# A change to a kernel

A Trainium2 kernel in raw Bass. Each change is traced through the code before it is run; then its result is given, and at the end why.

## The inputs

The reference program's inputs, by name, type and shape:

~~~text
x: float32 [12500, 128]
src: int32 [400000]
dst: int32 [400000]
edge_attr_64: float32 [400000, 64]
L0_gnn_W: float32 [128, 128]
L0_gnn_a_left: float32 [16, 8]
L0_gnn_a_right: float32 [16, 8]
L0_gnn_bias: float32 [128]
L1_gnn_Wq: float32 [128, 128]
L1_gnn_bq: float32 [128]
L1_gnn_Wk: float32 [128, 128]
L1_gnn_bk: float32 [128]
L1_gnn_Wv: float32 [128, 128]
L1_gnn_bv: float32 [128]
L1_gnn_We: float32 [64, 128]
L1_gnn_Wskip: float32 [128, 128]
L1_gnn_bskip: float32 [128]
L1_gnn_g1: float32 [128]
L1_gnn_b1: float32 [128]
L1_gnn_g2: float32 [128]
L1_gnn_b2: float32 [128]
L1_gnn_Wf1: float32 [128, 512]
L1_gnn_bf1: float32 [512]
L1_gnn_Wf2: float32 [512, 128]
L1_gnn_bf2: float32 [128]
~~~

## The kernel

This version passes the check below. Parts that the changes do not touch are left out, as marked.

~~~python
from contextlib import ExitStack
import concourse.bass as bass
from concourse import mybir
F32 = mybir.dt.float32
BF16 = mybir.dt.bfloat16
I32 = mybir.dt.int32
WORDS = 4
ALU = mybir.AluOpType
ACT = mybir.ActivationFunctionType
AX = mybir.AxisListType
P = 128
NODES, EDGES, D, H, ED, FF = 12500, 400000, 128, 8, 64, 512
# ... lines 13 to 19 left out
NPAD = BLOCKS * P
FLAG_TILES = 25
HC = C + 1
ROW0 = H * HC + H
AGG = H * HC
# ... lines 25 to 30 left out
PARTS = 3
FAR = 2.0 ** 100
NBLK = 3
EPS_LN = 1e-5
assert UNITS % RING == 0 and BLOCKS % NBLK == 0
def has(j, d, total):
    return 0 <= j + d < total if isinstance(j, int) else True
def staggered(eng, lead, lag, step, total=UNITS, ring=RING, head=0):
    head = head or ring
    for s in range(-lead, head):
        step(s, s % ring)
    with eng.Fori(head, total - 2 * ring + 1, ring) as base:
        for p in range(ring):
            step(base + p, p)
    for s in range(total - ring, total + lag):
        step(s, s % ring)
def laps(j, p, ring, n):
    if isinstance(j, int):
        return n * (j // ring + 1)
    return (j - p) * (n // ring) + n if n % ring == 0 else ((j - p) * n) // ring + n
def over_ring(eng, total, ring, step):
    for p in range(ring):
        step(p, p)
    with eng.Fori(ring, total - 2 * ring + 1, ring) as base:
        for p in range(ring):
            step(base + p, p)
    for p in range(ring):
        step(total - ring + p, p)
def gate(eng, passed):
    eng.sem_inc(passed, 1)
class Store:
    def __init__(self, nc, ctx, whole):
        self.nc, self.ctx, self.whole, self.counted = nc, ctx, whole, []
    def sb(self, name, shape, dt=F32):
        return self.ctx.enter_context(self.nc.sbuf_tensor(name, shape, dt))
    def ps(self, name, shape, dt=F32):
        return self.ctx.enter_context(self.nc.psum_tensor(name, shape, dt))
    def sem(self, name):
        self.counted.append(self.ctx.enter_context(self.nc.semaphore(name)))
        return self.counted[-1]
    def dma_sem(self, name):
        return self.whole.enter_context(self.nc.semaphore(name))
    def ring_sems(self, name, n):
        return [self.dma_sem(f"{name}{i}") for i in range(n)]
    def over(self):
        with self.nc.Block() as block:
            @block.sync
            def _(sp):
                for sem in self.counted:
                    sp.sem_clear(sem)
class Names:
    pass
def constants(nc, st, k):
# ... lines 84 to 90 left out
    with nc.Block() as block:
        @block.gpsimd
        def _(pool):
            nc.gpsimd.iota(iota_i[:, :], pattern=[[1, P]], base=0, channel_multiplier=0).then_inc(iota_s, 1)
            nc.gpsimd.iota(part_i[:, :], pattern=[[0, 1]], base=0, channel_multiplier=1).then_inc(iota_s, 1)
            nc.gpsimd.iota(unit_i[:, :], pattern=[[1, UNITS]], base=0, channel_multiplier=0).then_inc(iota_s, 1)
        @block.vector
        def _(dve):
# ... lines 99 to 111 left out
        def _(sp):
            n = 0
            for dst, src in k.loads:
                sp.dma_start(dst, src).then_inc(k.loaded, 16)
                n += 16
            sp.wait_ge(k.loaded, n)
def unit_tables(nc, st, k, a):
# ... lines 119 to 131 left out
    step = st.sem("u_step")
# ... lines 133 to 135 left out
    with nc.Block() as block:
        @block.sync
        def _(sp):
            sp.dma_start(last_i[:, :], a["last_dst"].to_broadcast([BLOCKS, GROUPS])).then_inc(last_in, 16)
        @block.vector
        def _(dve):
# ... lines 142 to 174 left out
        def _(pe):
            pe.wait_ge(begun_s, 1)
            for i in range(2):
                nc.tensor.matmul(pb[i][:, :], k.ones[0:BLOCKS, :], begun[:, i * half:(i + 1) * half],
                                 start=True, stop=True).then_inc(counted, 1)
            pe.wait_ge(met_s, 1)
            for i in range(2):
                nc.tensor.matmul(pm[i][:, :], k.ones[0:BLOCKS, :], met[:, i * (GPAD // 2):(i + 1) * (GPAD // 2)],
                                 start=True, stop=True).then_inc(counted, 1)
class RunFlags:
# ... lines 185 to 201 left out
    def on_vector(self, dve):
        nc = self.nc
        dve.wait_ge(self.come, 32)
        nc.vector.tensor_tensor(self.flag[:, :], self.here[:, :], self.prev[:, :], ALU.not_equal).then_inc(self.made, 1)
        dve.wait_ge(self.made, 1)
        nc.vector.tensor_scalar(self.neg[:, :], self.flag[:, :], -3.0e38, None, ALU.mult).then_inc(self.made, 1)
class NodeCodes:
# ... lines 209 to 217 left out
    def on_vector(self, dve):
# ... lines 219 to 235 left out
    def on_scalar(self, act):
        act.wait_ge(self.made, 12)
        act.dma_start(self.to.rearrange("b r c -> b (r c)"), self.rows[:, :, :, :].rearrange("b r a c -> b (r a c)")).then_inc(self.out, 16)
class EdgeCodes:
# ... lines 240 to 256 left out
    def on_vector(self, dve):
# ... lines 258 to 274 left out
    def on_scalar(self, act):
# ... lines 276 to 288 left out
    def stored(self, act):
        act.wait_ge(self.out, 16 * EDGE_ROWS)
class Split:
    def __init__(self, nc, st, name, shape):
        self.nc = nc
        self.left = [st.sb(f"{name}_left{i}", shape) for i in range(2)]
        self.part_done = [st.sem(f"{name}_part{i}") for i in range(2)]
        self.left_done = [st.sem(f"{name}_leftd{i}") for i in range(2)]
    def on_vector(self, dve, j, value, part, done):
        nc = self.nc
        for i in range(PARTS):
            last = nc.vector.tensor_copy(part(i), value)
            if i == PARTS - 1:
                last.then_inc(done, 1)
                return
            last.then_inc(self.part_done[i], 1)
            dve.wait_ge(self.part_done[i], j + 1)
            left = self.left[i]
            nc.vector.tensor_tensor(left[tuple(slice(None) for _ in left.shape)], value, part(i), ALU.subtract).then_inc(self.left_done[i], 1)
            dve.wait_ge(self.left_done[i], j + 1)
            value = left[tuple(slice(None) for _ in left.shape)]
def project0(nc, st, k, a, table0, tgt0, neg_rows, node_codes):
# ... lines 311 to 316 left out
    split = Split(nc, st, "p_split", [P, 3, H])
    pw = st.ps("p_pw", [P, 2 * H])
    pp = [st.ps(f"p_pp{i}", [P, 3, D + 2 * H]) for i in range(NBLK)]
    w_ready, w_mm = st.sem("p_w_ready"), st.sem("p_w_mm")
    x_in = st.ring_sems("p_x_in", NBLK)
    mm_done, res_done, copied = st.sem("p_mm_done"), st.sem("p_res_done"), st.sem("p_copied")
    ones_set = st.sem("p_ones_set")
    stored = st.ring_sems("p_stored", NBLK)
    steps = BLOCKS // 3
# ... lines 326 to 328 left out
    with nc.Block() as block:
        @block.sync
        def _(sp):
            def step(j, p):
                if has(j, -NBLK, steps):
                    sp.wait_ge(mm_done, j - NBLK + 1)
                sp.dma_start(xt[:, p, :], xs[bass.ds(j, 1), :, :].rearrange("o p c -> (o p) c")).then_inc(x_in[p], 16)
            over_ring(sp, steps, NBLK, step)
        @block.gpsimd
        def _(pool):
            flags.on_pool(pool)
        @block.tensor
        def _(pe):
            nc.tensor.matmul(pw[:, :], k.w0t[:, :], k.att0[:, :], start=True, stop=True).then_inc(w_mm, 1)
            pe.wait_ge(w_ready, 2)
            def step(j, p):
                if has(j, -NBLK, steps):
                    pe.wait_ge(res_done, j - NBLK + 1)
                pe.wait_ge(x_in[p], laps(j, p, NBLK, 16))
                for b in range(3):
                    last = nc.tensor.matmul(pp[p][:, b, :], xt[:, p, b * P:(b + 1) * P], wcat[:, :], start=True, stop=True)
                last.then_inc(mm_done, 1)
            over_ring(pe, steps, NBLK, step)
        @block.vector
        def _(dve):
            nc.vector.tensor_copy(wcat[:, 0:D], k.w0[:, :]).then_inc(w_ready, 1)
            dve.wait_ge(w_mm, 1)
# ... lines 356 to 361 left out
            def step(j, p):
                if has(j, -NBLK, steps):
                    dve.wait_ge(stored[p], laps(j - NBLK, p, NBLK, 32))
                dve.wait_ge(mm_done, j + 1)
                for b in range(3):
                    nc.vector.tensor_copy(res[:, p, b, 0:AGG].rearrange("p (h c) -> p h c", c=HC)[:, :, 0:C],
                                          pp[p][:, b, 0:D].rearrange("p (h c) -> p h c", c=C)).then_inc(copied, 1)
                nc.vector.tensor_copy(res[:, p, :, AGG:], pp[p][:, :, D:D + H]).then_inc(copied, 1)
                split.on_vector(dve, j, pp[p][:, :, D + H:], lambda i: parts[:, p, :, i, :], res_done)
            over_ring(dve, steps, NBLK, step)
        @block.scalar
        def _(act):
            nodes.on_scalar(act)
            def step(j, p):
                act.wait_ge(res_done, j + 1)
                act.wait_ge(copied, 4 * j + 4)
                act.dma_start(t0[bass.ds(j, 1), :, :, :].rearrange("o p b c -> (o p) b c"), res[:, p, :, :]).then_inc(stored[p], 16)
                act.dma_start(t1[bass.ds(j, 1), :, :, :].rearrange("o p b c -> (o p) b c"), parts[:, p, :, :, :].rearrange("p b i h -> p b (i h)")).then_inc(stored[p], 16)
            over_ring(act, steps, NBLK, step)
            for p in range(NBLK):
                act.wait_ge(stored[p], laps(steps - NBLK + p, p, NBLK, 32))
            act.wait_ge(nodes.out, 16)
def rows_of(table, b):
    return table.rearrange("(b p) c -> b p c", p=P)[bass.ds(b, 1), :, :].rearrange("o p c -> (o p) c")
def layer_buffers(nc, st, u, name, sum_banks):
# ... lines 387 to 395 left out
    u.p_sum = [st.ps(f"{name}_p_sum{i}", [P, H, HC]) for i in range(sum_banks)]
    u.cols_in = st.ring_sems(name + "_cols_in", RING)
    u.stored = st.ring_sems(name + "_stored", RING)
# ... lines 399 to 401 left out
    u.acc_done, u.sp_passed = st.sem(name + "_acc_done"), st.sem(name + "_sp_passed")
def unit_registers(nc, sp, k, regs, j):
    sp.load(regs, k.ureg[0:1, bass.ds(j, 1), :].rearrange("a o c -> a (o c)"))
    return (sp.snap(regs[0], min_val=0, max_val=GROUPS - 1), sp.snap(regs[1], min_val=0, max_val=BLOCKS - 1),
            sp.snap(regs[2], min_val=0, max_val=BLOCKS - 1))
def store_sums(nc, sp, u, j, p, blk, agg):
    sp.wait_ge(u.acc_done, j + 1)
    gate(sp, u.sp_passed)
    if has(j, -1, UNITS):
        q = (p - 1) % RING
        sp.wait_ge(u.stored[q], laps(j - 1, q, RING, 16))
        gate(sp, u.sp_passed)
    sp.dma_start(rows_of(agg, blk), u.acc[:, p, :, :].rearrange("p h c -> p (h c)")).then_inc(u.stored[p], 16)
def store_last_sums(nc, sp, k, u, agg):
# ... lines 416 to 418 left out
    for p in range(RING):
        sp.wait_ge(u.stored[p], laps(UNITS - RING + p, p, RING, 16))
def load_targets(nc, sp, a, u, j, p, grp):
    if has(j, -RING, UNITS):
        sp.wait_ge(u.rel_done, j - RING + 1)
        gate(sp, u.sp_passed)
    sp.dma_start(u.cols[:, p, :], a["dst_cols"][bass.ds(grp, 1), :, :].rearrange("o p c -> (o p) c")).then_inc(u.cols_in[p], 16)
class Gather:
    def __init__(self, nc, st, k, a, name, table, width):
# ... lines 428 to 432 left out
        self.gathered = st.ring_sems(name + "_gathered", RING)
        self.indexed, self.landed, self.passed = (st.sem(name + n) for n in ("_indexed", "_landed", "_pool_passed"))
        self.loaded, self.free = (nc.gpsimd.alloc_register(name + n) for n in ("_loaded", "_free"))
# ... lines 436 to 441 left out
    def on_pool(self, pool, units_read):
# ... lines 443 to 445 left out
        def step(g, p):
            slot, half, before = p % RING, p // RING, (p - 1) % RING
            if slot == 0:
                pool.wait_ge(self.indexed, laps(g, 0, RING, RING) // RING if isinstance(g, int) else g // RING + 1)
                gate(pool, self.passed)
            if has(g, -RING, GPAD):
                pool.wait_ge(units_read, pool.snap(self.free, min_val=1, max_val=UNITS))
                gate(pool, self.passed)
            for t in range(TILES):
# ... lines 455 to 458 left out
                if t == 0 and has(g, 1 - RING, GPAD):
                    pool.load(self.loaded, self.k.free_at[0:1, bass.ds(g + 1, 1)])
                    pool.reg_alu(self.free, self.loaded, 1, ALU.max)
            if has(g, -1, GPAD):
                pool.wait_ge(self.gathered[before], laps(g - 1, before, RING, 16 * TILES))
                gate(pool, self.landed)
            if slot == 0 and has(g, RING, GPAD):
                self.copy_index(g + RING, 1 - half)
        over_ring(pool, GPAD, PACK, step)
# ... lines 468 to 475 left out
    def wait_landed(self, dve):
        dve.wait_ge(self.landed, dve.snap(self.need, min_val=1, max_val=GROUPS))
        gate(dve, self.passed)
def unit_scalars(nc, act, k, u, j, p, last_use):
    if has(j, -RING, UNITS):
        act.wait_ge(last_use, j - RING + 1)
    nc.scalar.copy(u.unit[:, p, :], k.ucol[:, bass.ds(j, 1), :].rearrange("p o c -> p (o c)")).then_inc(u.ucol_in, 1)
def place_edges(nc, dve, u, j, p):
    dve.wait_ge(u.cols_in[p], laps(j, p, RING, 16))
    dve.wait_ge(u.ucol_in, j + 1)
    nc.vector.tensor_scalar(u.rel[:, p, :], u.cols[:, p, :], u.unit[:, p, 0:1], None, ALU.subtract).then_inc(u.rel_done, 1)
# ... lines 487 to 492 left out
        last = nc.vector.tensor_scalar(u.hot[:, p, t, :], k.iota_b[:, :], u.rel[:, p, t:t + 1], None, ALU.is_equal)
    last.then_inc(u.hot_done, 1)
def copy_hot(nc, act, u, j, p):
# ... lines 496 to 498 left out
    nc.scalar.copy(u.hot_f[:, p, :, :], u.hot[:, p, :, :]).then_inc(u.hot_f_done, 1)
# ... lines 500 to 504 left out
        last = nc.tensor.transpose(u.p_hot[:, t, :], u.hot[:, p, t, :], k.ident_b[:, :])
    last.then_inc(u.hot_mm, 1)
def copy_hot_t(nc, act, u, j, p, last_use):
# ... lines 508 to 510 left out
    nc.scalar.copy(u.hot_t[:, p, :, :], u.p_hot[:, :, :]).then_inc(u.hot_t_done, 1)
# ... lines 512 to 518 left out
        last = nc.tensor.matmul(u.p_sum[p % banks][:, :, :].rearrange("p h c -> p (h c)"), u.hot_f[:, p, t, :],
                                u.wgt[:, p, t, :, :].rearrange("p h c -> p (h c)"), start=(t == 0), stop=(t == TILES - 1))
    last.then_inc(u.sum_mm, 1)
def gat_layer(nc, st, k, a, table0, tgt0, agg0, edge_codes):
    u = Names()
    layer_buffers(nc, st, u, "g", 2)
    tblk = st.sb("g_tblk", [P, RING, PARTS, H], BF16)
    score = st.sb("g_score", [P, RING, TILES * H])
    leak = st.sb("g_leak", [P, RING, TILES, H])
    p_tgt = [st.ps(f"g_p_tgt{i}", [P, TILES, H]) for i in range(2)]
    p_w = [st.ps(f"g_p_w{i}", [P, TILES, H]) for i in range(2)]
    tblk_in = st.ring_sems("g_tblk_in", RING)
# ... lines 531 to 536 left out
    with nc.Block() as block:
        @block.sync
        def _(sp):
            def step(j, p):
                grp, blk, old = unit_registers(nc, sp, k, regs, j)
                load_targets(nc, sp, a, u, j, p, grp)
                if has(j, -RING, UNITS):
                    sp.wait_ge(tgt_mm, j - RING + 1)
                    gate(sp, u.sp_passed)
                sp.dma_start(tblk[:, p, :, :].rearrange("p i h -> p (i h)"), rows_of(tgt0, blk)).then_inc(tblk_in[p], 16)
                if has(j, -RING, UNITS):
                    store_sums(nc, sp, u, j - RING, p, old, agg0)
            gather.load(sp)
            over_ring(sp, UNITS, RING, step)
            store_last_sums(nc, sp, k, u, agg0)
        @block.gpsimd
        def _(pool):
            gather.on_pool(pool, u.wgt_done)
        @block.vector
        def _(dve):
            codes.on_vector(dve)
            nc.vector.memset(u.acc[:, RING - 1, :, :], 0.0).then_inc(zeroed, 1)
            dve.wait_ge(zeroed, 1)
            def step(s, p):
                if has(s, 3, UNITS):
                    place_edges(nc, dve, u, s + 3, (p + 3) % RING)
                if has(s, 1, UNITS):
# ... lines 564 to 568 left out
                    nc.vector.tensor_tensor(score[:, q, :].rearrange("p (t h) -> p t h", h=H), here, p_tgt[q % 2][:, :, :], ALU.add).then_inc(score_done, 1)
                if has(s, -1, UNITS):
                    j, q = s - 1, (p - 1) % RING
                    dve.wait_ge(u.sum_mm, j + 1)
                    if has(j, -RING, UNITS):
                        dve.wait_ge(u.stored[q], laps(j - RING, q, RING, 16))
                    if has(j, -1, UNITS):
                        dve.wait_ge(u.acc_done, j)
                    nc.vector.scalar_tensor_tensor(
                        out=u.acc[:, q, :, :].rearrange("p h c -> p (h c)"), in0=u.acc[:, (q - 1) % RING, :, :].rearrange("p h c -> p (h c)"),
                        scalar=u.unit[:, q, 1:2], in1=u.p_sum[q % 2][:, :, :].rearrange("p h c -> p (h c)"),
                        op0=ALU.mult, op1=ALU.add).then_inc(u.acc_done, 1)
                if has(s, 3, UNITS):
                    make_hot(nc, dve, k, u, s + 3, (p + 3) % RING)
                if has(s, 1, UNITS):
                    j, q = s + 1, (p + 1) % RING
                    dve.wait_ge(score_done, j + 1)
                    nc.vector.scalar_tensor_tensor(
                        out=leak[:, q, :, :].rearrange("p t h -> p (t h)"), in0=score[:, q, :], scalar=0.2,
                        in1=score[:, q, :], op0=ALU.mult, op1=ALU.max).then_inc(leak_done, 1)
                if has(s, 0, UNITS):
# ... lines 590 to 593 left out
                    nc.vector.tensor_tensor(
                        u.wgt[:, p, :, :, :], rows[:, bass.ds(slot, 1), :, 0:AGG].rearrange("p o t (h c) -> p (o t) h c", h=H),
                        p_w[p % 2][:, :, :].unsqueeze(3).to_broadcast([P, TILES, H, HC]), ALU.mult).then_inc(u.wgt_done, 1)
                if has(s, 1, UNITS):
                    dve.reg_mov(last_slot, gather.at)
            staggered(dve, 3, 1, step)
        @block.scalar
        def _(act):
            codes.load(act)
            codes.on_scalar(act)
            def step(s, p):
                if has(s, 4, UNITS):
                    unit_scalars(nc, act, k, u, s + 4, (p + 4) % RING, u.acc_done)
                if has(s, 3, UNITS):
                    copy_hot(nc, act, u, s + 3, (p + 3) % RING)
                    copy_hot_t(nc, act, u, s + 3, (p + 3) % RING, tgt_mm)
                if has(s, 1, UNITS):
                    j, q = s + 1, (p + 1) % RING
                    act.wait_ge(leak_done, j + 1)
                    if has(j, -2, UNITS):
                        act.wait_ge(u.wgt_done, j - 1)
                    nc.scalar.activation(p_w[q % 2][:, :, :], leak[:, q, :, :], ACT.Exp).then_inc(u.exp_done, 1)
            staggered(act, 4, 0, step)
            codes.stored(act)
        @block.tensor
        def _(pe):
            def step(s, p):
                if has(s, 2, UNITS):
                    j, q = s + 2, (p + 2) % RING
                    pe.wait_ge(u.hot_t_done, j + 1)
                    pe.wait_ge(tblk_in[q], laps(j, q, RING, 16))
                    if has(j, -2, UNITS):
                        pe.wait_ge(score_done, j - 1)
                    for t in range(TILES):
                        for i in range(PARTS):
                            last = nc.tensor.matmul(p_tgt[q % 2][:, t, :], u.hot_t[:, q, t, :], tblk[:, q, i, :],
                                                    start=(i == 0), stop=(i == PARTS - 1))
                    last.then_inc(tgt_mm, 1)
                if has(s, 3, UNITS):
                    transpose_hot(nc, pe, k, u, s + 3, (p + 3) % RING)
                if has(s, 0, UNITS):
                    sum_edges(nc, pe, u, s, p)
            staggered(pe, 3, 0, step)
def step_rows(table, j):
    return table.rearrange("(s b p) c -> s p b c", b=NBLK, p=P)[bass.ds(j, 1), :, :, :].rearrange("o p b c -> (o p) b c")
class LayerNorm:
    def __init__(self, nc, st, name):
        self.nc = nc
        self.stats = st.sb(name + "_stats", [P, NBLK, 6])
        self.mv = st.sb(name + "_mv", [P, NBLK, 2])
        self.std = st.sb(name + "_std", [P, NBLK])
        self.rstd = st.sb(name + "_rstd", [P, NBLK])
        self.stats_done, self.mv_done = st.sem(name + "_stats_done"), st.sem(name + "_mv_done")
        self.passed = st.sem(name + "_passed")
        self.std_done, self.rstd_done = st.sem(name + "_std_done"), st.sem(name + "_rstd_done")
    def moments(self, dve, j, y):
        nc = self.nc
        for b in range(NBLK):
            last = nc.vector.bn_stats(self.stats[:, b, :], y[:, b, :])
        last.then_inc(self.stats_done, 1)
        dve.wait_ge(self.stats_done, j + 1)
        gate(dve, self.passed)
        for b in range(NBLK):
            last = nc.vector.bn_aggr(self.mv[:, b, :], self.stats[:, b, :])
        last.then_inc(self.mv_done, 1)
    def normalize(self, dve, j, y, out, done):
        nc = self.nc
        dve.wait_ge(self.std_done, j + 1)
        nc.vector.reciprocal(self.rstd[:, :], self.std[:, :]).then_inc(self.rstd_done, 1)
        dve.wait_ge(self.rstd_done, j + 1)
        for b in range(NBLK):
            last = nc.vector.tensor_scalar(out[:, b, :], y[:, b, :], self.mv[:, b, 0:1], self.rstd[:, b:b + 1],
                                           ALU.subtract, ALU.mult)
        last.then_inc(done, 1)
    def on_scalar(self, act, k, j):
        act.wait_ge(self.mv_done, j + 1)
        self.nc.scalar.activation(self.std[:, :], self.mv[:, :, 1], ACT.Sqrt, bias=k.eps[:, 0:1]).then_inc(self.std_done, 1)
# ... lines 671 to 781 stand in the diff
    u.acc = st.sb("e_acc", [P, RING, H, HC])
    hot_f = st.sb("e_hot_f", [P, RING, TILES, P])
    hot_t = st.sb("e_hot_t", [P, RING, TILES, P], BF16)
    last_hot = st.sb("e_last_hot", [P, RING, TILES, P], BF16)
    wgt = st.sb("e_wgt", [P, RING, TILES, H, HC])
    ke = st.sb("e_ke", [P, 2, TILES, D])
    ve = st.sb("e_ve", [P, 4, TILES, H, HC])
    attr = st.sb("e_attr", [2 * ED, RING, TILES // 2, P])
    code = st.sb("e_code", [P, RING, TILES * P], BF16)
    node_code = st.sb("e_node_code", [P, RING, 2, P], BF16)
    neg = st.sb("e_neg", [TILES * H, RING, P])
    qblk = st.sb("e_qblk", [P, RING, PARTS, D], BF16)
    prod = st.sb("e_prod", [P, TILES * H, C])
    logit = st.sb("e_logit", [P, RING, TILES, H])
    runmax = st.sb("e_runmax", [TILES * H, 2, P])
    high = st.sb("e_high", [P, 2, TILES, H], BF16)
    low = st.sb("e_low", [P, 2, TILES, H], BF16)
    far = st.sb("e_far", [P, H], BF16)
    one_row = st.sb("e_one_row", [P, P], BF16)
    less_far = st.sb("e_less_far", [P, TILES * H], BF16)
    newmax = st.sb("e_newmax", [P, 2, H])
    top = st.sb("e_top", [P, 2, H])
    top_high = st.sb("e_top_high", [P, 2, H], BF16)
    top_low = st.sb("e_top_low", [P, 2, H], BF16)
    drop = st.sb("e_drop", [P, 2, H])
    scale = st.sb("e_scale", [P, 2, H])
    shifted = st.sb("e_shifted", [P, 2, TILES, H])
    scaled = st.sb("e_scaled", [P, H, HC])
    p_x = st.ps("e_p_x", [P, TILES, P])
    p_y = st.ps("e_p_y", [P, TILES, P])
    p_e_wide = st.ps("e_p_e", [P, TILES, 2 * D])
    p_e = p_e_wide[:, :, 0:D]
    p_q = st.ps("e_p_q", [P, TILES, D])
    p_both = st.ps("e_p_sum", [P, 512])
    p_sum = p_both[:, 0:AGG]
    p_w = p_both[:, AGG:AGG + TILES * H].rearrange("p (t h) -> p t h", t=TILES)
    p_turn = st.ps("e_p_turn", [P, 512])
    p_lt = p_turn[0:TILES * H, 0:P]
    p_top = p_turn[:, P:P + TILES * H].rearrange("p (t h) -> p t h", t=TILES)
    p_max = st.ps("e_p_max", [P, 512])
    p_run_flat = p_max[:, 0:TILES * H]
    p_run = p_run_flat.rearrange("p (t h) -> p t h", t=TILES)
    p_node = p_max[:, TILES * H:2 * TILES * H].rearrange("p (t h) -> p t h", t=TILES)
    u.stored = st.ring_sems("e_stored", RING)
    e_in = st.ring_sems("e_e_in", RING)
    code_in = st.ring_sems("e_code_in", RING)
    blk_in = st.ring_sems("e_blk_in", RING)
    u.ucol_in, u.acc_done, u.sp_passed = (st.sem("e_" + n) for n in ("ucol_in", "acc_done", "sp_passed"))
    hot_t_mm, hot_t_done, last_hot_mm, last_hot_done, hot_mm, hot_f_done = (
        st.sem("e_" + n) for n in ("hot_t_mm", "hot_t_done", "last_hot_mm", "last_hot_done", "hot_mm", "hot_f_done"))
# ... lines 832 to 839 left out
    gather = Gather(nc, st, k, a, "e", kv_table, 2 * D)
    GROUP_TILES = edge_codes.rearrange("(g t) r e -> g r t e", t=TILES)
    GROUP_NEG = neg_rows.rearrange("(g t) h e -> g (t h) e", t=TILES)
    with nc.Block() as block:
        @block.sync
        def _(sp):
# ... lines 846 to 849 left out
            def step(j, p):
                grp = sp.snap(regs[3 * p], min_val=0, max_val=GROUPS - 1)
                blk = sp.snap(regs[3 * p + 1], min_val=0, max_val=BLOCKS - 1)
                if has(j, -RING, UNITS):
                    sp.wait_ge(hot_mm, j - RING + 1)
                    gate(sp, u.sp_passed)
                    sp.wait_ge(last_hot_mm, j - RING + 1)
                    gate(sp, u.sp_passed)
                    sp.wait_ge(hot_t_mm, j - RING + 1)
                    gate(sp, u.sp_passed)
# ... lines 860 to 863 left out
                if has(j, -RING, UNITS):
                    sp.wait_ge(e_mm, j - RING + 1)
                    gate(sp, u.sp_passed)
                sp.dma_start(attr[:, p, :, :].rearrange("p b e -> p (b e)"), a["attr_t"][bass.ds(grp, 1), :, :].rearrange("o p c -> (o p) c")).then_inc(e_in[p], 16)
                if has(j, -RING, UNITS):
                    sp.wait_ge(q_mm, j - RING + 1)
                    gate(sp, u.sp_passed)
                sp.dma_start(qblk[:, p, :, :].rearrange("p i c -> p (i c)"), rows_of(q_table, blk)).then_inc(blk_in[p], 16)
                if has(j, -RING, UNITS):
                    sp.wait_ge(run_done, j - RING + 1)
                    gate(sp, u.sp_passed)
# ... lines 875 to 889 left out
        @block.gpsimd
        def _(pool):
            gather.on_pool(pool, ve_done)
        @block.vector
        def _(dve):
# ... lines 895 to 907 left out
            gate(dve, code_ready)
            def step(s, p):
# ... lines 910 to 914 left out
                if has(s, -1, UNITS):
# ... lines 916 to 918 left out
                    nc.vector.tensor_tensor(scaled[:, :, :], u.acc[:, (p - 2) % RING, :, :],
                                            scale[:, c, :].unsqueeze(2).to_broadcast([P, H, HC]), ALU.mult).then_inc(scaled_done, 1)
                if has(s, 0, UNITS):
                    dve.wait_ge(u.ucol_in, s + 1)
                    dve.wait_ge(newmax_done, s + 1)
                    nc.vector.scalar_tensor_tensor(out=top[:, b, :], in0=top[:, c, :], scalar=u.unit[:, p, 2:3], in1=newmax[:, b, :],
                                                   op0=ALU.add, op1=ALU.max).then_inc(top_done, 1)
                if has(s, 1, UNITS):
                    dve.wait_ge(blk_in[n], laps(s + 1, n, RING, 32))
                    dve.wait_ge(lt_mm, s + 2)
                    nc.vector.tensor_tensor_scan(runmax[:, c, :], neg[:, n, :], p_lt, -3.0e38, ALU.add, ALU.max).then_inc(run_done, 1)
                if has(s, 0, UNITS):
                    dve.wait_ge(top_done, s + 1)
                    nc.vector.tensor_tensor(drop[:, b, :], top[:, c, :], top[:, b, :], ALU.subtract).then_inc(drop_done, 1)
                if has(s, 3, UNITS):
# ... lines 934 to 936 left out
                    nc.vector.tensor_tensor(ke[:, c, :, :], here[:, :, 0:D], p_e[:, :, :], ALU.add).then_inc(ke_done, 1)
                if has(s, 0, UNITS):
                    dve.wait_ge(top_high_done, s + 1)
                    nc.vector.tensor_tensor(top_low[:, b, :], top[:, b, :], top_high[:, b, :], ALU.subtract).then_inc(top_low_done, 1)
                if has(s, 3, UNITS):
                    if has(s, -1, UNITS):
                        dve.wait_ge(wgt_done, s)
                    nc.vector.tensor_tensor(ve[:, (p + 3) % 4, :, :, 0:C], here[:, :, D:].rearrange("p t (h c) -> p t h c", h=H),
                                            p_e[:, :, :].rearrange("p t (h c) -> p t h c", h=H), ALU.add).then_inc(ve_done, 1)
                if has(s, 2, UNITS):
                    dve.wait_ge(ke_done, s + 3)
                    dve.wait_ge(q_mm, s + 3)
                    nc.vector.tensor_tensor(prod[:, :, :].rearrange("p (t h) c -> p t (h c)", t=TILES), ke[:, b, :, :], p_q[:, :, :], ALU.mult).then_inc(prod_done, 1)
                if has(s, 4, UNITS):
                    gather.advance(dve, s + 4, n4)
                if has(s, 0, UNITS):
                    dve.wait_ge(top_mm, s + 1)
                    nc.vector.tensor_tensor(shifted[:, b, :, :], logit[:, p, :, :], p_top, ALU.subtract).then_inc(shifted_done, 1)
                if has(s, 1, UNITS):
                    dve.wait_ge(high_done, s + 2)
                    nc.vector.tensor_tensor(low[:, c, :, :], p_run, high[:, c, :, :], ALU.subtract).then_inc(low_done, 1)
                if has(s, 2, UNITS):
                    dve.wait_ge(prod_done, s + 3)
                    nc.vector.tensor_reduce(out=logit[:, n2, :, :].rearrange("p t h -> p (t h)"), in_=prod[:, :, :], op=ALU.add, axis=AX.X).then_inc(logit_done, 1)
                if has(s, 0, UNITS):
                    dve.wait_ge(exp_done, s + 1)
                    nc.vector.tensor_tensor(
                        wgt[:, p, :, :, :], ve[:, p % 4, :, :, :], p_w.unsqueeze(3).to_broadcast([P, TILES, H, HC]), ALU.mult).then_inc(wgt_done, 1)
            staggered(dve, 4, 1, step)
        @block.scalar
        def _(act):
            one = k.ones[:, 0:1]
            def step(s, p):
                b = p % 2
                c, n3, n4 = 1 - b, (p + 3) % RING, (p + 4) % RING
                if has(s, 0, UNITS):
# ... lines 973 to 975 left out
                    nc.scalar.copy(top_high[:, b, :], top[:, b, :]).then_inc(top_high_done, 1)
# ... lines 977 to 979 left out
                    nc.scalar.activation(scale[:, b, :], drop[:, b, :], ACT.Exp, bias=u.unit[:, p, 2:3]).then_inc(scale_done, 1)
                if has(s, -1, UNITS):
                    q = (p - 1) % RING
                    if has(s, -1 - RING, UNITS):
                        act.wait_ge(u.stored[q], laps(s - 1 - RING, q, RING, 16))
                    act.wait_ge(sum_mm, s)
                    nc.scalar.copy(u.acc[:, q, :, :].rearrange("p h c -> p (h c)"), p_sum).then_inc(u.acc_done, 1)
                if has(s, 1, UNITS):
# ... lines 988 to 991 left out
                    nc.scalar.copy(high[:, c, :, :], p_run).then_inc(high_done, 1)
                if has(s, 0, UNITS):
# ... lines 994 to 997 left out
                    nc.scalar.activation(p_w, shifted[:, b, :, :], ACT.Exp).then_inc(exp_done, 1)
                if has(s, 4, UNITS):
# ... lines 1000 to 1003 left out
                    nc.scalar.activation(hot_t[:, n4, :, :], p_x[:, :, :], ACT.Relu, bias=one).then_inc(hot_t_done, 1)
                if has(s, 3, UNITS):
# ... lines 1006 to 1008 left out
                    nc.scalar.activation(hot_f[:, n3, :, :], p_y[:, :, :], ACT.Relu, bias=one).then_inc(hot_f_done, 1)
# ... lines 1010 to 1012 left out
                    nc.scalar.activation(last_hot[:, n3, :, :], p_x[:, :, :], ACT.Relu, bias=one).then_inc(last_hot_done, 1)
            staggered(act, 4, 1, step)
        @block.tensor
        def _(pe):
            pe.wait_ge(zeroed, 6)
            pe.wait_ge(code_ready, 3)
            def step(s, p):
                b = p % 2
                c, n, n2, n3, n4 = 1 - b, (p + 1) % RING, (p + 2) % RING, (p + 3) % RING, (p + 4) % RING
                if has(s, -1, UNITS):
# ... lines 1023 to 1028 left out
                    nc.tensor.matmul(p_sum, k.ident[:, :], scaled[:, :, :].rearrange("p h c -> p (h c)"), start=False, stop=True).then_inc(sum_mm, 1)
                if has(s, 1, UNITS):
# ... lines 1031 to 1034 left out
                    gate(pe, pe_passed)
                    nc.tensor.transpose(p_run_flat, runmax[:, c, :], k.ident[0:TILES * H, 0:TILES * H]).then_inc(run_mm, 1)
# ... lines 1037 to 1044 left out
                if has(s, 4, UNITS):
# ... lines 1046 to 1049 left out
                    pe.wait_ge(code_in[n4], laps(s + 4, n4, RING, 32))
                    nc.tensor.matmul(p_x[:, :, :].rearrange("p t e -> p (t e)"), node_code[:, n4, 0, :], code[:, n4, :], start=True, stop=True).then_inc(hot_t_mm, 1)
                    pe.wait_ge(e_in[n4], laps(s + 4, n4, RING, 16))
# ... lines 1053 to 1071 left out
                if has(s, 3, UNITS):
                    pe.wait_ge(code_in[n3], laps(s + 3, n3, RING, 32))
# ... lines 1074 to 1085 left out
                if has(s, 2, UNITS):
# ... lines 1087 to 1091 left out
                    nc.tensor.transpose(p_lt, logit[:, n2, :, :].rearrange("p t h -> p (t h)"), k.ident[:, :]).then_inc(lt_mm, 1)
                if has(s, 3, UNITS):
                    pe.wait_ge(blk_in[n3], laps(s + 3, n3, RING, 32))
# ... lines 1095 to 1101 left out
def finish(nc, st, k, agg1, node1, out):
# ... lines 1103 to 1115 left out
    xb = st.sb("z_xb", [P, NBLK, D])
# ... lines 1117 to 1120 left out
    stats = [st.sb(f"z_stats{i}", [P, NBLK, 6]) for i in range(3)]
    mv = st.sb("z_mv", [P, 3 * NBLK, 2])
    std = st.sb("z_std", [P, 3 * NBLK])
    rstd = st.sb("z_rstd", [P, 3 * NBLK])
    p_t = st.ps("z_p_t", [P, NBLK * P])
# ... lines 1126 to 1128 left out
    loaded_a = st.ring_sems("z_loaded_a", NBLK)
    loaded_x = st.ring_sems("z_loaded_x", NBLK)
    stored = st.ring_sems("z_stored", NBLK)
    den_done, rec_done, conv_done, y1_done, t1_done, hb_done = (st.sem("z_" + n) for n in ("den_done", "rec_done", "conv_done", "y1_done", "t1_done", "hb_done"))
    t_mm, ht_done, f_mm, act_done, o_mm = (st.sem("z_" + n) for n in ("t_mm", "ht_done", "f_mm", "act_done", "o_mm"))
    y2_done, t2_done, xb_done, y3_done, res_done = (st.sem("z_" + n) for n in ("y2_done", "t2_done", "xb_done", "y3_done", "res_done"))
    stats1_done, stats2_done, stats3_done, mv_done, std_done, rstd_done = (
        st.sem("z_" + n) for n in ("stats1_done", "stats2_done", "stats3_done", "mv_done", "std_done", "rstd_done"))
    passed, ready = st.sem("z_passed"), st.sem("z_ready")
    steps = BLOCKS // NBLK
# ... lines 1139 to 1145 left out
    with nc.Block() as block:
        @block.sync
        def _(sp):
            def step(j, p):
                if has(j, -NBLK, steps):
                    sp.wait_ge(y1_done, j - NBLK + 1)
                sp.dma_start(agg[:, p, :, :, :].rearrange("p b h c -> p b (h c)"), step_rows(agg1, j)).then_inc(loaded_a[p], 16)
                sp.dma_start(skip[:, p, :, :], half_rows(0, j)).then_inc(loaded_a[p], 16)
                if has(j, -NBLK, steps):
                    sp.wait_ge(xb_done, j - NBLK + 1)
                    gate(sp, passed)
                sp.dma_start(x1[:, p, :, :], half_rows(1, j)).then_inc(loaded_x[p], 16)
            sp.dma_start(less_bf2[:, :], k.bf2_col).then_inc(row_in, 16)
            over_ring(sp, steps, NBLK, step)
        @block.vector
        def _(dve):
# ... lines 1162 to 1166 left out
            def moments(y, i, count, stats_done):
                for b in range(NBLK):
                    last = nc.vector.bn_stats(stats[i][:, b, :], y[:, b, :])
                last.then_inc(stats_done, 1)
                dve.wait_ge(stats_done, count)
                gate(dve, passed)
                for b in range(NBLK):
                    last = nc.vector.bn_aggr(mv[:, i * NBLK + b, :], stats[i][:, b, :])
                return last
# ... lines 1176 to 1243 left out
        def _(pe):
# ... lines 1245 to 1267 left out
        def _(act):
# ... lines 1269 to 1288 left out
        def _(pool):
            def step(j, p):
                pool.wait_ge(res_done, j + 1)
                pool.dma_start(step_rows(out, j), res[:, p, :, :]).then_inc(stored[p], 16)
            over_ring(pool, steps, NBLK, step)
            for p in range(NBLK):
                pool.wait_ge(stored[p], laps(steps - NBLK + p, p, NBLK, 16))
def build(nc, a, out):
    def scratch(name, shape):
        return nc.dram_tensor(name, shape, F32, kind="Internal").ap()
    table0 = scratch("table0", [NPAD, ROW0])
    tgt0 = nc.dram_tensor("tgt0", [NPAD, PARTS * H], BF16, kind="Internal").ap()
    q_table = nc.dram_tensor("q_table", [NPAD, PARTS * D], BF16, kind="Internal").ap()
    agg0 = scratch("agg0", [NPAD, AGG])
    kv_table = scratch("kv_table", [NPAD, 2 * D])
    node1 = scratch("node1", [NPAD, NODE1])
# ... lines 1305 to 1309 left out
        st = Store(nc, ctx, ctx)
        k = Names()
        k.iota, k.ident, k.ones = st.sb("k_iota", [P, P]), st.sb("k_ident", [P, P]), st.sb("k_ones", [P, P])
        k.iota_b, k.ident_b = st.sb("k_iota_b", [P, P], BF16), st.sb("k_ident_b", [P, P], BF16)
        k.eps, k.part, k.block_start = st.sb("k_eps", [P, 1]), st.sb("k_part", [P, 1]), st.sb("k_block_start", [P, 1])
# ... lines 1315 to 1319 left out
        k.bias0 = st.sb("k_bias0", [P, D])
        k.wcat1, k.bcat1, k.we = st.sb("k_wcat1", [P, 4 * D]), st.sb("k_bcat1", [P, 4 * D]), st.sb("k_we", [2 * ED, 2 * D])
# ... lines 1322 to 1325 left out
        k.loaded = st.dma_sem("k_loaded")
# ... lines 1327 to 1397 left out
~~~

## The check

Each version is built for the chip and then run in the instruction-level simulator with its race detector on. The run must end, and the outputs must be finite and agree with the reference within bounds. A version can fail by a data race, a semaphore race, a deadlock, NaN or inf, wrong values, a read of memory that it has not written, or a refusal by the build. The simulator fills memory that was never written with NaN and refuses most reads of bytes that still belong to an earlier tile.

## Change 1, to the kernel above

~~~diff
--- before.py
+++ after.py
@@ -671,111 +671,187 @@
 def middle(nc, st, k, a, agg0, kv_table, q_table, node1):
     agg = st.sb("m_agg", [P, NBLK, NBLK, H, HC])
     xin = st.sb("m_xin", [P, NBLK, NBLK, D])
+    xb = st.sb("m_xb", [P, 2, NBLK, D])
     den = st.sb("m_den", [P, NBLK, H])
     rec = st.sb("m_rec", [P, NBLK, H])
     att = st.sb("m_att", [P, NBLK, D])
-    attb = st.sb("m_attb", [P, NBLK, D])
-    y = st.sb("m_y", [P, NBLK, D])
+    y = st.sb("m_y", [P, 2, NBLK, D])
+    stats = st.sb("m_stats", [P, NBLK, 6])
+    mv = st.sb("m_mv", [P, 2, NBLK, 2])
+    std = st.sb("m_std", [P, NBLK])
+    rstd = st.sb("m_rstd", [P, 2, NBLK])
+    shift = st.sb("m_shift", [P, 2, NBLK])
     x1t = st.sb("m_x1t", [P, NBLK, P])
+    x1b = st.sb("m_x1b", [P, 2, NBLK, D])
     node = st.sb("m_node", [P, NBLK, NBLK, NODE1])
     kv = st.sb("m_kv", [P, NBLK, NBLK, 2 * D])
+    q = st.sb("m_q", [P, NBLK, D])
+    left = [st.sb(f"m_left{i}", [P, NBLK, D]) for i in range(2)]
+    qparts = st.sb("m_qparts", [P, NBLK, NBLK, PARTS, D], BF16)
     p_t = st.ps("m_p_t", [P, NBLK, P])
-    p_w = [st.ps(f"m_p_w{b}", [P, 4 * D]) for b in range(NBLK)]
-    qparts = st.sb("m_qparts", [P, NBLK, NBLK, PARTS, D], BF16)
-    q = st.sb("m_q", [P, NBLK, D])
-    split = Split(nc, st, "m_split", [P, NBLK, D])
-    q_done = st.sem("m_q_done")
-    ln = LayerNorm(nc, st, "m_ln")
+    p_w = st.ps("m_p_w", [P, NBLK, 4 * D])
     loaded = st.ring_sems("m_loaded", NBLK)
-    stored = st.ring_sems("m_stored", NBLK)
-    scaled, den_done, rec_done = st.sem("m_scaled"), st.sem("m_den_done"), st.sem("m_rec_done")
-    att_done, attb_done, y_done = st.sem("m_att_done"), st.sem("m_attb_done"), st.sem("m_y_done")
-    x1_done, t_mm, x1t_done = st.sem("m_x1_done"), st.sem("m_t_mm"), st.sem("m_x1t_done")
-    w_mm, split_done, node_done = st.sem("m_w_mm"), st.sem("m_split_done"), st.sem("m_node_done")
+    stored_n = st.ring_sems("m_stored_n", NBLK)
+    stored_q = st.ring_sems("m_stored_q", NBLK)
+    scaled, passed, sp_passed = st.sem("m_scaled"), st.sem("m_passed"), st.sem("m_sp_passed")
+    xb_done, den_done, rec_done, att_done, y_done = (st.sem("m_" + n) for n in ("xb_done", "den_done", "rec_done", "att_done", "y_done"))
+    stats_done, mv_done, std_done, rstd_done, shift_done = (
+        st.sem("m_" + n) for n in ("stats_done", "mv_done", "std_done", "rstd_done", "shift_done"))
+    x1_done, x1b_done, t_mm, x1t_done, w_mm = (st.sem("m_" + n) for n in ("x1_done", "x1b_done", "t_mm", "x1t_done", "w_mm"))
+    kv_done, node_done, q_done, left_done, part_done = (st.sem("m_" + n) for n in ("kv_done", "node_done", "q_done", "left_done", "part_done"))
     steps = BLOCKS // NBLK
+    def over_blocks(row):
+        return row.unsqueeze(1).to_broadcast([P, NBLK, D])
     with nc.Block() as block:
         @block.sync
         def _(sp):
             def step(j, p):
                 if has(j, -NBLK, steps):
                     sp.wait_ge(y_done, j - NBLK + 1)
+                    gate(sp, sp_passed)
                 sp.dma_start(agg[:, p, :, :, :].rearrange("p b h c -> p b (h c)"), step_rows(agg0, j)).then_inc(loaded[p], 16)
                 sp.dma_start(xin[:, p, :, :], step_rows(a["x_rows"], j)).then_inc(loaded[p], 16)
+                if has(j, -2, steps):
+                    o = (p - 2) % NBLK
+                    sp.wait_ge(part_done, PARTS * (j - 1))
+                    gate(sp, sp_passed)
+                    sp.dma_start(step_rows(q_table, j - 2), qparts[:, o, :, :, :].rearrange("p b i c -> p b (i c)")).then_inc(stored_q[o], 16)
             over_ring(sp, steps, NBLK, step)
+            for j in range(steps - 2, steps):
+                sp.wait_ge(part_done, PARTS * (j + 1))
+                gate(sp, sp_passed)
+                sp.dma_start(step_rows(q_table, j), qparts[:, j % NBLK, :, :, :].rearrange("p b i c -> p b (i c)")).then_inc(stored_q[j % NBLK], 16)
+            for p in range(NBLK):
+                sp.wait_ge(stored_q[p], laps(steps - NBLK + p, p, NBLK, 16))
+        @block.gpsimd
+        def _(pool):
+            def step(s, p):
+                if has(s, 2, steps):
+                    n, e = (p + 2) % NBLK, p % 2
+                    pool.wait_ge(loaded[n], laps(s + 2, n, NBLK, 32))
+                    if has(s, 0, steps):
+                        pool.wait_ge(y_done, s + 1)
+                    nc.gpsimd.tensor_tensor(xb[:, e, :, :], xin[:, n, :, :], over_blocks(k.bias0[:, :]), ALU.add).then_inc(xb_done, 1)
+                if has(s, 0, steps):
+                    o = p % NBLK
+                    pool.wait_ge(x1_done, s + 1)
+                    if has(s, -2, steps):
+                        pool.wait_ge(node_done, s - 1)
+                    nc.gpsimd.tensor_tensor(x1b[:, p % 2, :, :], node[:, o, :, D:], over_blocks(k.bcat1[:, 3 * D:]), ALU.add).then_inc(x1b_done, 1)
+                if has(s, -1, steps):
+                    o = (p - 1) % NBLK
+                    pool.wait_ge(kv_done, s)
+                    gate(pool, passed)
+                    pool.dma_start(step_rows(kv_table, s - 1), kv[:, o, :, :]).then_inc(stored_n[o], 16)
+                    pool.wait_ge(node_done, s)
+                    gate(pool, passed)
+                    pool.dma_start(step_rows(node1, s - 1), node[:, o, :, :]).then_inc(stored_n[o], 16)
+            staggered(pool, 2, 1, step, steps, 2 * NBLK)
+            for p in range(NBLK):
+                pool.wait_ge(stored_n[p], laps(steps - NBLK + p, p, NBLK, 32))
         @block.vector
         def _(dve):
             nc.vector.tensor_scalar(k.wcat1[:, 0:D], k.wcat1[:, 0:D], float(C) ** -0.5, None, ALU.mult).then_inc(scaled, 1)
             nc.vector.tensor_scalar(k.bcat1[:, 0:D], k.bcat1[:, 0:D], float(C) ** -0.5, None, ALU.mult).then_inc(scaled, 1)
             dve.wait_ge(scaled, 2)
             def step(s, p):
-                j, n = s + 1, (p + 1) % NBLK
+                j, n, o, e, f = s + 1, (p + 1) % NBLK, p % NBLK, p % 2, (p + 1) % 2
                 if has(s, 1, steps):
                     dve.wait_ge(loaded[n], laps(j, n, NBLK, 32))
                     nc.vector.tensor_scalar(den[:, :, :], agg[:, n, :, :, C], 1e-16, None, ALU.add).then_inc(den_done, 1)
+                if has(s, 0, steps):
+                    dve.wait_ge(w_mm, s + 1)
+                    nc.vector.tensor_tensor(q[:, :, :], p_w[:, :, 0:D], over_blocks(k.bcat1[:, 0:D]), ALU.add).then_inc(q_done, 1)
+                if has(s, 1, steps):
                     dve.wait_ge(den_done, j + 1)
                     nc.vector.reciprocal(rec[:, :, :], den[:, :, :]).then_inc(rec_done, 1)
+                if has(s, 0, steps):
+                    if has(s, -NBLK, steps):
+                        dve.wait_ge(stored_n[o], laps(s - NBLK, o, NBLK, 32))
+                    nc.vector.tensor_tensor(kv[:, o, :, :], p_w[:, :, D:3 * D],
+                                            k.bcat1[:, D:3 * D].unsqueeze(1).to_broadcast([P, NBLK, 2 * D]), ALU.add).then_inc(kv_done, 1)
+                if has(s, 1, steps):
                     dve.wait_ge(rec_done, j + 1)
                     nc.vector.tensor_tensor(att[:, :, :].rearrange("p b (h c) -> p b h c", h=H), agg[:, n, :, :, 0:C],
                                             rec[:, :, :].unsqueeze(3).to_broadcast([P, NBLK, H, C]), ALU.mult).then_inc(att_done, 1)
+                if has(s, 0, steps):
+                    dve.wait_ge(part_done, PARTS * s + 1)
+                    nc.vector.tensor_tensor(left[0][:, :, :], q[:, :, :], qparts[:, o, :, 0, :], ALU.subtract).then_inc(left_done, 1)
+                if has(s, 1, steps):
                     dve.wait_ge(att_done, j + 1)
-                    nc.vector.tensor_tensor(attb[:, :, :], att[:, :, :], k.bias0[:, :].unsqueeze(1).to_broadcast([P, NBLK, D]), ALU.add).then_inc(attb_done, 1)
-                    dve.wait_ge(attb_done, j + 1)
-                    nc.vector.tensor_tensor(y[:, :, :], attb[:, :, :], xin[:, n, :, :], ALU.add).then_inc(y_done, 1)
+                    dve.wait_ge(xb_done, j + 1)
+                    if has(s, -1, steps):
+                        dve.wait_ge(x1_done, s)
+                    nc.vector.tensor_tensor(y[:, f, :, :], att[:, :, :], xb[:, f, :, :], ALU.add).then_inc(y_done, 1)
+                if has(s, 0, steps):
+                    dve.wait_ge(x1b_done, s + 1)
+                    nc.vector.tensor_tensor(node[:, o, :, 0:D], p_w[:, :, 3 * D:], x1b[:, e, :, :], ALU.add).then_inc(node_done, 1)
+                if has(s, 1, steps):
                     dve.wait_ge(y_done, j + 1)
-                    ln.moments(dve, j, y[:, :, :])
+                    for b in range(NBLK):
+                        last = nc.vector.bn_stats(stats[:, b, :], y[:, f, b, :])
+                    last.then_inc(stats_done, 1)
                 if has(s, 0, steps):
-                    dve.wait_ge(w_mm, s + 1)
+                    dve.wait_ge(part_done, PARTS * s + 2)
+                    nc.vector.tensor_tensor(left[1][:, :, :], left[0][:, :, :], qparts[:, o, :, 1, :], ALU.subtract).then_inc(left_done, 1)
+                if has(s, 1, steps):
+                    dve.wait_ge(stats_done, j + 1)
+                    gate(dve, passed)
                     for b in range(NBLK):
-                        w = p_w[b]
-                        nc.vector.tensor_tensor(kv[:, p, b, :], w[:, D:3 * D], k.bcat1[:, D:3 * D], ALU.add).then_inc(split_done, 1)
-                        nc.vector.tensor_tensor(q[:, b, :], w[:, 0:D], k.bcat1[:, 0:D], ALU.add).then_inc(split_done, 1)
-                        nc.vector.tensor_tensor(node[:, p, b, 0:D], w[:, 3 * D:], k.bcat1[:, 3 * D:], ALU.add).then_inc(split_done, 1)
+                        last = nc.vector.bn_aggr(mv[:, f, b, :], stats[:, b, :])
+                    last.then_inc(mv_done, 1)
+                    dve.wait_ge(std_done, j + 1)
+                    nc.vector.reciprocal(rstd[:, f, :], std[:, :]).then_inc(rstd_done, 1)
+                    dve.wait_ge(rstd_done, j + 1)
+                    nc.vector.scalar_tensor_tensor(out=shift[:, f, :], in0=mv[:, f, :, 0], scalar=-1.0, in1=rstd[:, f, :],
+                                                   op0=ALU.mult, op1=ALU.mult).then_inc(shift_done, 1)
+            staggered(dve, 1, 0, step, steps, 2 * NBLK)
+        @block.scalar
+        def _(act):
+            def step(s, p):
+                j, n, o, f = s + 1, (p + 1) % NBLK, p % NBLK, (p + 1) % 2
+                if has(s, 0, steps):
+                    if has(s, -NBLK, steps):
+                        act.wait_ge(stored_q[o], laps(s - NBLK, o, NBLK, 16))
+                    act.wait_ge(q_done, s + 1)
+                    nc.scalar.copy(qparts[:, o, :, 0, :], q[:, :, :]).then_inc(part_done, 1)
+                    for i in range(2):
+                        act.wait_ge(left_done, 2 * s + i + 1)
+                        nc.scalar.copy(qparts[:, o, :, i + 1, :], left[i][:, :, :]).then_inc(part_done, 1)
                 if has(s, 1, steps):
+                    act.wait_ge(mv_done, j + 1)
+                    nc.scalar.activation(std[:, :], mv[:, f, :, 1], ACT.Sqrt, bias=k.eps[:, 0:1]).then_inc(std_done, 1)
                     if has(j, -NBLK, steps):
-                        dve.wait_ge(stored[n], laps(j - NBLK, n, NBLK, 48))
-                    ln.normalize(dve, j, y[:, :, :], node[:, n, :, D:], x1_done)
-                if has(s, 0, steps):
-                    dve.wait_ge(split_done, 9 * s + 9)
-                    nc.vector.tensor_tensor(node[:, p, :, 0:D], node[:, p, :, 0:D], node[:, p, :, D:], ALU.add).then_inc(node_done, 1)
-                    split.on_vector(dve, s, q[:, :, :], lambda i: qparts[:, p, :, i, :], q_done)
-            staggered(dve, 1, 0, step, steps, NBLK)
+                        act.wait_ge(stored_n[n], laps(j - NBLK, n, NBLK, 32))
+                    act.wait_ge(shift_done, j + 1)
+                    for b in range(NBLK):
+                        last = nc.scalar.activation(node[:, n, b, D:], y[:, f, b, :], ACT.Identity, bias=shift[:, f, b:b + 1], scale=rstd[:, f, b:b + 1])
+                    last.then_inc(x1_done, 1)
+                    if has(s, 0, steps):
+                        act.wait_ge(w_mm, s + 1)
+                    act.wait_ge(t_mm, j + 1)
+                    nc.scalar.copy(x1t[:, :, :], p_t[:, :, :]).then_inc(x1t_done, 1)
+            staggered(act, 1, 0, step, steps, 2 * NBLK)
         @block.tensor
         def _(pe):
             pe.wait_ge(scaled, 2)
             def step(j, p):
+                o = p % NBLK
                 pe.wait_ge(x1_done, j + 1)
                 if has(j, -1, steps):
                     pe.wait_ge(x1t_done, j)
                 for b in range(NBLK):
-                    last = nc.tensor.transpose(p_t[:, b, :], node[:, p, b, D:], k.ident[:, :])
+                    last = nc.tensor.transpose(p_t[:, b, :], node[:, o, b, D:], k.ident[:, :])
                 last.then_inc(t_mm, 1)
+                if has(j, -1, steps):
+                    pe.wait_ge(q_done, j)
+                    pe.wait_ge(kv_done, j)
+                    pe.wait_ge(node_done, j)
                 pe.wait_ge(x1t_done, j + 1)
-                if has(j, -1, steps):
-                    pe.wait_ge(node_done, j)
                 for b in range(NBLK):
-                    last = nc.tensor.matmul(p_w[b][:, :], x1t[:, b, :], k.wcat1[:, :], start=True, stop=True)
+                    last = nc.tensor.matmul(p_w[:, b, :], x1t[:, b, :], k.wcat1[:, :], start=True, stop=True)
                 last.then_inc(w_mm, 1)
             over_ring(pe, steps, NBLK, step)
-        @block.scalar
-        def _(act):
-            def step(j, p):
-                ln.on_scalar(act, k, j)
-                act.wait_ge(t_mm, j + 1)
-                if has(j, -1, steps):
-                    act.wait_ge(w_mm, j)
-                nc.scalar.copy(x1t[:, :, :], p_t[:, :, :]).then_inc(x1t_done, 1)
-            over_ring(act, steps, NBLK, step)
-        @block.gpsimd
-        def _(pool):
-            def step(j, p):
-                pool.wait_ge(node_done, j + 1)
-                pool.dma_start(step_rows(kv_table, j), kv[:, p, :, :]).then_inc(stored[p], 16)
-                pool.dma_start(step_rows(node1, j), node[:, p, :, :]).then_inc(stored[p], 16)
-                pool.wait_ge(q_done, j + 1)
-                pool.dma_start(step_rows(q_table, j), qparts[:, p, :, :, :].rearrange("p b i c -> p b (i c)")).then_inc(stored[p], 16)
-            over_ring(pool, steps, NBLK, step)
-            for p in range(NBLK):
-                pool.wait_ge(stored[p], laps(steps - NBLK + p, p, NBLK, 48))
 def edge_layer(nc, st, k, a, kv_table, q_table, neg_rows, edge_codes, node_codes, agg1):
     u = Names()
     u.unit = st.sb("e_unit", [P, RING, 3])
~~~

### Trace

1. The diff, in order.
- Buffers: `xb`, `y`, `mv`, `rstd`, `shift`, `x1b` get two halves; `stats`, `std`, `left`, `q` are single; `attb`, `Split` and `LayerNorm` go; `p_w` becomes one PSUM tensor `[P, 3, 512]`.
- Semaphores: `stored` splits into `stored_n` (kv and node) and `stored_q`; `sp_passed`, `passed`, `xb_done`, `shift_done`, `x1b_done`, `kv_done`, `left_done`, `part_done` are new.
- SP also stores `qparts`, two steps late.
- Pool computes `xb` and `x1b`, and stores kv and node one step late.
- DVE interleaves block s with block s+1; ACT makes the parts, `std`, x1 and `x1t`; PE adds waits on `q_done` and `kv_done`.
- The three `staggered` calls pass ring 3 (or `steps, 2 * NBLK` as total and ring 6).

2. Signature: `staggered(eng, lead, lag, step, total, ring, head)`. The calls give total=steps, ring=6, head=6. NPAD must cover 12500 nodes and BLOCKS divide by 3: 98 blocks round up to 99, so steps is 33 if the hidden lines do only that. Is ring 6 compatible with 33? The loop is `Fori(6, 33-12+1=22, 6)`: bases 6, 12, 18, covering 6..23. The tail is `range(27, 33+lag)`. Steps 24, 25, 26 would be skipped. So steps must be a multiple of 6 for coverage. `over_ring(eng, steps, 3, step)` accepts 33. BLOCKS is on a line left out.

3. What constrains BLOCKS? `unit_tables` uses `k.ones[0:BLOCKS, :]` as a matmul operand and `[BLOCKS, GROUPS]` tiles, so BLOCKS is at most 128. `BLOCKS % NBLK == 0` is asserted, and `steps = BLOCKS // 3`. Candidates: 99 (steps 33), 102 (steps 34), 108 (steps 36). 12500/128 = 97.66, so 98 blocks hold the nodes and 99 is the smallest multiple of 3. The former call `staggered(dve, 1, 0, step, steps, NBLK)` with 33: Fori(3, 28, 3) gives bases 3..27, covering 3..29, then the tail 30..32. This is right for 33.

4. With head absent and ring 6, is anything able to rescue 33? `head = head or ring` allows a separate head, and this parameter exists with no printed caller using it. With head=9, ring=6, total=33: Fori(9, 22, 6) gives 9, 15, 21, covering 9..26, and the tail starts at 27. That is exact cover. The parameter therefore suits 33 with ring 6, where head must be total mod 6 plus a multiple of 6. But is the sixth positional argument head? Order: eng, lead, lag, step, total, ring, head. `staggered(dve, 1, 0, step, steps, 2 * NBLK)` binds eng=dve, lead=1, lag=0, step, total=steps, ring=6; head stays 0, so head=6. Head 9 is not passed.

5. In such a loop with head 9, p would run 0..5 for base 9, so p mod 3 agrees with j mod 3, yet p % 2 would be 0 for s=9 while the head's `s % ring` gives 3 for s=9. The parity would flip only if consistently mismatched. With head 6 parity and slot agree: base 6 is even and a multiple of 3.

6. Follow the case steps=33. DVE: prologue s=-1, then 0..5, loop 6..23, tail 27..32. At s=23, `has(s, 1, steps)` is true and DVE works on block j=24 for the front half (`den`, `y`, moments) while the back half is block 23. DVE then goes to s=27: front block 28, back block 27. So DVE fronts run through 24 and then 28. At s=27, `dve.wait_ge(loaded[n], laps(28, 4 % 3 = 1, 3, 32))` with p = 27 % 6 = 3, n=1: laps is 32*(28//3+1)=320, so ten loads of slot 1 (blocks 1..28). SP's step 28 needs `y_done >= 26`. DVE has made y for blocks 0..24, which is 25. SP stops at step 28, before its loads. DVE waits for ever on 320 in `loaded[1]`, which reaches 288. That is a hang.

7. Could Pool or ACT free it? `y_done` is incremented only by DVE. Pool likewise jumps from s=23 to s=27, and ACT too. Nothing else raises `y_done` or `loaded[1]`. So with steps 33 the run deadlocks on every schedule. With steps 36, Fori(6, 25, 6) gives 6, 12, 18, 24, covering 6..29, and the tail 30..35 closes. The verdict therefore turns on BLOCKS.

8. Evidence for BLOCKS in printed code. The `BLOCKS % NBLK == 0` of the printed assert demands only a multiple of 3, and the diff leaves that assert unchanged. `FLAG_TILES = 25` and EDGES/128 = 3125 = 25*125 concern edges only. `middle` and `finish` both step by 3. A padded count of 99 is the natural one; 102 also breaks (34: loop bases 6, 12, 18, tail from 28), and only multiples of 18, such as 108, leave no gap between loop and tail. The lines that define BLOCKS are left out.

9. Other places, for a padding that covers. PSUM: `p_t` is 1536 bytes, one bank; `p_w` is 3 × 2048 bytes; each matmul writes 512 fp32. Whether the allocator starts `p_w` on a bank edge depends on `p_t` being padded; the former `p_t` followed by three 2 KiB tensors met the same question, and `p_pp` in `project0` has slices of 1728 bytes. That placement is decided by the allocator.

10. Engine legality: Pool's `tensor_tensor` reads `xin`, `k.bias0`, `node`, `k.bcat1`, all SBUF, so the Trainium skill's PSUM page bars nothing here. DVE's operations with `p_w` have one PSUM input each. ACT's bias and scale are `[P, 1]` SBUF slices. `bcat1[:, 3D:]` is not touched by the scaling of `0:D`.

11. Ordering: ACT's prologue s=-1 makes x1 of block 0 after `shift_done >= 1`, set by DVE at s=-1. For s=0, DVE's q waits `w_mm >= 1`, from PE step 0 after ACT's `x1t_done`; ACT then makes part 0, DVE `left[0]`, ACT part 1, and DVE reaches y for block 1 needing `x1_done >= 1` and `xb_done >= 2`. Pool's prologue gives `xb` of blocks 0 and 1 at s=-2, -1. DVE's node needs `x1b_done >= 1`, from Pool s=0, whose earlier half waits `y_done >= 1` and `loaded[2]`. No cycle.

12. Reuse: DVE rewrites `q` at s+1 after `left[0]` and part 0 finished, since `part_done` waits cover 3s+2. `left[0]` at s+1 follows `part_done >= 3s+4`, so both lefts were read. `y[f]` is rewritten two blocks on after `x1_done >= s`, which closes it. `qparts` reuse waits `stored_q`. `mv` and `shift` halves are protected by the same chain.

13. Weighing: the first certain fault, for the smallest padding, is the skipped steps 24 to 26, met as DVE waiting on `loaded[1]` with SP waiting on `y_done >= 26`. For a padding to a multiple of 18 blocks the loops leave no gap, and the riskiest new access is then the store of `qparts` against ACT's rewrite, closed by `act.wait_ge(stored_q[o], laps(s - NBLK, o, NBLK, 16))`. The printed `BLOCKS % NBLK == 0` asks only for a multiple of 3, and 12500 nodes give 99 blocks, so a hang is the forecast.

Verdict before the run: it deadlocks (chance of passing: 34 in 100).

### Result

The version deadlocked.

~~~text
DeadlockException: Deadlock detected!
simulate(): machine quiescent with 11 timeline(s) still parked — deadlock:
  Core 0: ACT waits for SP, SP waits for ACT.
  The program has branches, so an instruction said to be still to come may never run.
  Core 0: ACT is stuck at I-6264 (EventSemaphore, just before kernel.py:817): m_stored_q0 (Sem199) is 128 and must be >= 144. SP I-4975 (DMACopy, kernel.py:718) adds 16 on each pass of its loop, and SP is stuck in that loop at I-4970; 1 more instruction would add to it.
  Core 0: SP is stuck at I-4970 (EventSemaphore, just before kernel.py:718): m_part_done (Sem224) is 72 and must be >= 75. ACT I-6265 (TensorCopy, kernel.py:817) would add 1, but comes 1 instruction after I-6264, where ACT is stuck; 17 more instructions would add to it.
  Core 0: DVE is stuck at I-5791 (TensorScalarPtr, kernel.py:761): m_loaded1 (Sem194) is 288 and must be >= 320. SP I-4938 (DMACopy, kernel.py:712) adds 16 on each pass of its loop, and SP is stuck in that loop at I-4970; 3 more in
~~~

## Trying a fix

Step 6 found it: `DVE` holds `m_loaded1` at 288, needing 320. `m_part_done` at 72, with `ACT` needing 144 on `m_stored_q0`, shows blocks 24 to 26 skipped. The message is cut. Repair: head 9, plus the phase correction step 5 implies. Other printed `staggered` calls divide evenly.

~~~diff
--- before.py
+++ after.py
@@ -42,5 +42,5 @@
     with eng.Fori(head, total - 2 * ring + 1, ring) as base:
         for p in range(ring):
-            step(base + p, p)
+            step(base + p, (head + p) % ring)
     for s in range(total - ring, total + lag):
         step(s, s % ring)
@@ -747,5 +747,5 @@
                     gate(pool, passed)
                     pool.dma_start(step_rows(node1, s - 1), node[:, o, :, :]).then_inc(stored_n[o], 16)
-            staggered(pool, 2, 1, step, steps, 2 * NBLK)
+            staggered(pool, 2, 1, step, steps, 2 * NBLK, 2 * NBLK + steps % (2 * NBLK))
             for p in range(NBLK):
                 pool.wait_ge(stored_n[p], laps(steps - NBLK + p, p, NBLK, 32))
@@ -806,5 +806,5 @@
                     nc.vector.scalar_tensor_tensor(out=shift[:, f, :], in0=mv[:, f, :, 0], scalar=-1.0, in1=rstd[:, f, :],
                                                    op0=ALU.mult, op1=ALU.mult).then_inc(shift_done, 1)
-            staggered(dve, 1, 0, step, steps, 2 * NBLK)
+            staggered(dve, 1, 0, step, steps, 2 * NBLK, 2 * NBLK + steps % (2 * NBLK))
         @block.scalar
         def _(act):
@@ -832,5 +832,5 @@
                     act.wait_ge(t_mm, j + 1)
                     nc.scalar.copy(x1t[:, :, :], p_t[:, :, :]).then_inc(x1t_done, 1)
-            staggered(act, 1, 0, step, steps, 2 * NBLK)
+            staggered(act, 1, 0, step, steps, 2 * NBLK, 2 * NBLK + steps % (2 * NBLK))
         @block.tensor
         def _(pe):
~~~

With 33 steps the head covers blocks up to 8, the loop 9 to 26 and the tail 27 to 32. The corrected phase keeps both the three slots and the two halves continuous at each boundary; calls without a head keep their phases. The reuse chains of `y`, `xb`, `left`, `node` and `qparts` close when recounted. The remaining risk is a fault in a later phase that the deadlock hid, which looks small. Chance of passing: 88 in 100.

The patched version passed the check.

The run confirms that the skipped steps were the fault; the patched version was not run on a chip. It is a cure: head 9 closes the gap, and nothing of the change is given up, the two-deep buffers included. The `(head + p) % ring` hunk was not tested alone. `staggered` and `over_ring` still assert no exact cover; `BLOCKS % NBLK == 0` does not give `steps % NBLK == 0`, on which the `over_ring` calls of `middle` rely.

## Why change 1 failed

`staggered` runs its loop over `eng.Fori(head, total - 2 * ring + 1, ring)` and its tail from `total - ring`, so the two join only if `total - head` is a multiple of `ring`. Before the change DVE passed `NBLK`, and 33 steps divide by 3. The halves picked by `p % 2` also need `p` to alternate in parity from step to step, across both joins. By the code, a chip's waits would never be met either; not run.

The trace in hindsight. The forecast was right, for the right cause. Steps 2 and 6 decided it: the gap 24..26 after ring 6 is bound. Steps 2, 3 and 8 took 33 steps as likely, since the BLOCKS line is left out; the message's 144, 75 and 320 fit it.

False: step 6, "SP stops at step 28, before its loads", and step 13's "SP waiting on `y_done >= 26`". Step 28 does need that value, but SP never reaches it: SP stops at step 26, after that step's loads, on `part_done`; its `y_done` wait there needed 24, and 25 were made.

False: step 5, "The parity would flip only if consistently mismatched"; a head of 9 ends at s = 8, with p = 2, and an uncorrected loop would give p = 0 at s = 9, the same half twice. Step 9 left the bank placement open; the patched version keeps `p_w` as it is and passed.

False: step 9, that `p_pp` "has slices of 1728 bytes"; 1728 bytes is a whole `p_pp` tensor per partition, and each of its three slices of 144 fp32 values is 576 bytes.

False: step 1, that the calls "pass ring 3"; all three pass `2 * NBLK`, which is 6.

False: step 11, that y for block 1 needs `x1_done >= 1`. At s = 0 `has(s, -1, steps)` is false, so that wait first stands at s = 1, before y for block 2.

To carry over. When a change alters the total, the ring or the head given to a loop helper that splits into head, hardware loop and tail, compute the last step of the loop and the first of the tail for the real total, here 33 with ring 6.
